# Two-layer compressed interaction network with softmax-weighted feature products, summed per sample

A Trainium2 kernel in raw Bass, and a series of changes to it. Each change is traced through the code, then its result is given.

The 512 samples by 32 channels are cut into 128 tiles of 128 rows, and `tiles_of` drives the same tile sequence on all five engines. The first layer runs ahead of the second (`EW_LEAD`, `SB_LEAD`), and its per-sample sums leave through the two slots of `ks`. For the second layer, the sync engine moves split bf16 operands through DRAM into `a_rep` and `q_st`, GpSimd builds `a_diag` and `v_st`, the tensor engine forms the softmax arguments in three `psA` banks, the scalar engine applies exp, and the vector engine normalises. Weighted sums go to `z_dram`, and a final phase multiplies them by `cw1`. Ordering between engines is by explicit semaphores, whose targets in the tile loop are computed from the tile number.

## The reference

~~~python
import numpy as np
import jax
import jax.numpy as jnp
def _softmax(x, axis=-1):
    return jax.nn.softmax(x, axis=axis)
def _gelu(x):
    return jax.nn.gelu(x, approximate=True)
def _silu(x):
    return jax.nn.silu(x)
def _sigmoid(x):
    return jax.nn.sigmoid(x)
def _layernorm(x, axis=-1, eps=1e-05):
    m = jnp.mean(x, axis=axis, keepdims=True)
    v = jnp.var(x, axis=axis, keepdims=True)
    return (x - m) / jnp.sqrt(v + eps)
def _scatter_add(tgt, idx, src, axis=0):
    return tgt.at[idx].add(src)
def _segment_sum(src, seg, n):
    return jax.ops.segment_sum(src, seg, n)
kernel_name = 'mk_rec_standalone_d1_rec_r8_5ce131'
def setup_inputs(seed: int=0):
    np.random.seed(seed)
    _w = jnp.asarray
    def _rec_inputs():
        import jax
        import jax.numpy as jnp
        _rk = jax.random.key(seed)
        r_inputs = -0.00171016 + 1.00035 * jax.random.normal(jax.random.fold_in(_rk, 1), (512, 40, 32), jnp.float32)
        return r_inputs
    r_inputs = _rec_inputs()
    def _L0_rec_setup():
        import jax, jax.numpy as jnp
        import numpy as np
        B, F0, K = (256, 40, 32)
        CIN_SIZE = [200, 200]
        def _cin(inputs, params):
            Bb, F0_, Kk = inputs.shape
            res = inputs
            outs = []
            for wq, wk, wv, cw in params:
                x0_wk = inputs * wk
                x0_wv = inputs * wv
                xi_wq = res * wq
                phi = jnp.einsum('bfk,bgk->bkfg', x0_wk, xi_wq)
                alpha = jax.nn.softmax(phi, axis=2)
                x = alpha * jnp.transpose(x0_wv, (0, 2, 1))[:, :, :, None]
                x = x.reshape(Bb, Kk, -1)
                out = jnp.einsum('bkc,cj->bjk', x, cw[0])
                outs.append(out)
                res = out
            cat = jnp.concatenate(outs, axis=1)
            return cat.sum(axis=-1)
        key = jax.random.key(seed)
        ks = jax.random.split(key, 1 + 4 * len(CIN_SIZE))
        field_num = [F0] + CIN_SIZE
        d = {'inputs': jax.random.normal(ks[0], (B, F0, K), dtype=jnp.float32)}
        for i in range(len(CIN_SIZE)):
            d[f'wq{i}'] = jax.random.normal(ks[1 + 4 * i], (1, field_num[i], K), dtype=jnp.float32) * 0.05
            d[f'wk{i}'] = jax.random.normal(ks[2 + 4 * i], (1, F0, K), dtype=jnp.float32) * 0.05
            d[f'wv{i}'] = jax.random.normal(ks[3 + 4 * i], (1, F0, K), dtype=jnp.float32) * 0.05
            lim = (6.0 / (F0 * field_num[i] + field_num[i + 1])) ** 0.5
            d[f'cw{i}'] = jax.random.uniform(ks[4 + 4 * i], (1, F0 * field_num[i], field_num[i + 1]), minval=-lim, maxval=lim, dtype=jnp.float32)
        return d
    _L0_rec_all = _L0_rec_setup()
    _L0_rec_in = {k: v for k, v in _L0_rec_all.items() if k in ('wq0', 'wk0', 'wv0', 'cw0', 'wq1', 'wk1', 'wv1', 'cw1')}
    del _L0_rec_all
    return {'r_inputs': r_inputs, 'L0_rec_wq0': _L0_rec_in['wq0'], 'L0_rec_wk0': _L0_rec_in['wk0'], 'L0_rec_wv0': _L0_rec_in['wv0'], 'L0_rec_cw0': _L0_rec_in['cw0'], 'L0_rec_wq1': _L0_rec_in['wq1'], 'L0_rec_wk1': _L0_rec_in['wk1'], 'L0_rec_wv1': _L0_rec_in['wv1'], 'L0_rec_cw1': _L0_rec_in['cw1']}
def reference(r_inputs, L0_rec_wq0, L0_rec_wk0, L0_rec_wv0, L0_rec_cw0, L0_rec_wq1, L0_rec_wk1, L0_rec_wv1, L0_rec_cw1):
    import jax
    import jax.numpy as jnp
    def _L0_rec_ref(inputs, wq0, wk0, wv0, cw0, wq1, wk1, wv1, cw1):
        import jax, jax.numpy as jnp
        import numpy as np
        B, F0, K = (256, 40, 32)
        CIN_SIZE = [200, 200]
        def _cin(inputs, params):
            Bb, F0_, Kk = inputs.shape
            res = inputs
            outs = []
            for wq, wk, wv, cw in params:
                x0_wk = inputs * wk
                x0_wv = inputs * wv
                xi_wq = res * wq
                phi = jnp.einsum('bfk,bgk->bkfg', x0_wk, xi_wq)
                alpha = jax.nn.softmax(phi, axis=2)
                x = alpha * jnp.transpose(x0_wv, (0, 2, 1))[:, :, :, None]
                x = x.reshape(Bb, Kk, -1)
                out = jnp.einsum('bkc,cj->bjk', x, cw[0])
                outs.append(out)
                res = out
            cat = jnp.concatenate(outs, axis=1)
            return cat.sum(axis=-1)
        return _cin(inputs, [(wq0, wk0, wv0, cw0), (wq1, wk1, wv1, cw1)])
    y = _L0_rec_ref(r_inputs, L0_rec_wq0, L0_rec_wk0, L0_rec_wv0, L0_rec_cw0, L0_rec_wq1, L0_rec_wk1, L0_rec_wv1, L0_rec_cw1)
    return y
_drawn_inputs = setup_inputs
def setup_inputs(seed=0):
    import zlib
    import numpy as np
    out = dict(_drawn_inputs(seed))
    spreads = {}
    factors = {'L0_rec_wq0': 8.0, 'L0_rec_wk0': 8.0, 'L0_rec_wq1': 64.0, 'L0_rec_wk1': 64.0}
    for name, (base, spread) in spreads.items():
        noise = np.random.default_rng([zlib.crc32(name.encode()), seed]).standard_normal(out[name].shape)
        drawn = base * np.exp(spread * noise) if base else spread * noise
        out[name] = jnp.asarray(drawn.astype(out[name].dtype))
    for name, factor in factors.items():
        out[name] = (out[name] * factor).astype(out[name].dtype)
    return out
~~~

## The kernel

This version passes the check below.

~~~python
import concourse.bass as bass
from concourse import mybir
from contextlib import ExitStack
B, F, K, J = 512, 40, 32, 200
G = J
P = 128
TILES = B * K // P
BT = P // K
KH = 16
U = P // KH
FA, FB = 5, 8
GU = 4
NA = 6
C0 = F * F
CH0 = 124
NCH0 = -(-C0 // CH0)
C1, CH1 = F * G, 125
NCH1 = C1 // CH1
CHUNKS = FA * 2
ARG_BANK = [0, 1, 2, 0, 1, 2, 0, 1, 2, 1]
ARG_BACK = [4, 2, 4, 3, 3, 3, 3, 3, 3, 2]
EW_LEAD, SB_LEAD = 3, 2
EW_STEPS, Q_STEPS = 8, 11
def cin_kernel(nc, x_rows, x_units, w_rows, wv_units, cw0, cw1, ident_d, diag_a, sum_f, bcast_k, sum_k, fb_mask, out):
    f32, bf16 = mybir.dt.float32, mybir.dt.bfloat16
    ALU, ACT, AX = mybir.AluOpType, mybir.ActivationFunctionType, mybir.AxisListType
    with ExitStack() as ctx:
        def sb(name, shape, dt=f32):
            return ctx.enter_context(nc.sbuf_tensor(name, shape, dt))
        def pb(name, shape):
            return ctx.enter_context(nc.psum_tensor(name, shape, f32))
        def sem(name):
            return ctx.enter_context(nc.semaphore(name))
        a_parts = nc.dram_tensor("a_parts", (3, P, TILES * F), bf16, kind="Internal").ap()
        q_parts = nc.dram_tensor("q_parts", (2, 5, P, G), bf16, kind="Internal").ap()
        z_dram = nc.dram_tensor("z_dram", (B, F, G), f32, kind="Internal").ap()
        xr = sb("xr", [P, TILES * F])
        xu = sb("xu", [P, 2, U * FA])
        w_sb = sb("w_sb", [P, 5, G])
        wvu = sb("wvu", [P, 2, FA])
        wv_mask = sb("wv_mask", [P, 2, FA, FB])
        fbm = sb("fbm", [P, FB])
        cw0_sb = sb("cw0_sb", [P, NCH0, J])
        big = sb("big", [P, NCH1, J])
        ident = sb("ident", [P, P])
        dga = sb("dga", [P, KH], bf16)
        ones_f = sb("ones_f", [P, 32])
        bck = sb("bck", [P, GU, P])
        ones_k = sb("ones_k", [P, 32])
        amx = sb("amx", [P, TILES])
        amn = sb("amn", [P, TILES])
        E = sb("E", [P, 2, FA, GU * G])
        a_rep = sb("a_rep", [NA * KH, 2, U * FA, FB], bf16)
        a_diag = sb("a_diag", [P, 2, U * FA, KH, FB], bf16)
        q_st = sb("q_st", [P, 2, U, G], bf16)
        q_out = sb("q_out", [P, 2, 5, G], bf16)
        v_st = sb("v_st", [P, 2, U, FA, 32])
        rS = sb("rS", [P, G])
        zS = sb("zS", [P, 2, 2 * G])
        ks = sb("ks", [BT, 2, J])
        s0 = sb("s0", [P, 10, F])
        s0m = sb("s0m", [P, 2])
        arg0 = sb("arg0", [P, C0])
        w0 = sb("w0", [P, C0])
        y0 = sb("y0", [P, C0])
        y0T = sb("y0T", [P, NCH0, P])
        o0 = sb("o0", [P, J])
        qf = sb("qf", [P, 4, G])
        a0, q0, v0, m0, t0, sum0, rec0 = (s0[:, n, :] for n in range(7))
        bigf = big[:].rearrange("p c j -> p (c j)")
        NX = TILES * F
        a1 = bigf[:, 0:NX]
        a_hi = bigf[:, NX:NX + NX // 2].bitcast(bf16)
        a_md = bigf[:, NX + NX // 2:2 * NX].bitcast(bf16)
        a_lo = bigf[:, 2 * NX:2 * NX + NX // 2].bitcast(bf16)
        psA = pb("psA", [P, 3, 512])
        psS = pb("psS", [P, 512])
        psB = pb("psB", [P, 512])
        psZ = pb("psZ", [P, 512])
        psM = pb("psM", [P, 2, 512])
        loaded = sem("loaded")
        loaded_x = sem("loaded_x")
        loaded_cw1 = sem("loaded_cw1")
        prep = sem("prep")
        a_split = sem("a_split")
        a_stored = sem("a_stored")
        mask_ready = sem("mask_ready")
        diag_zeroed = sem("diag_zeroed")
        a_loaded = sem("a_loaded")
        a_built = sem("a_built")
        v_built = sem("v_built")
        q_split = sem("q_split")
        q_stored = sem("q_stored")
        q_loaded = sem("q_loaded")
        arg_done = sem("arg_done")
        exp_done = sem("exp_done")
        sum_done = sem("sum_done")
        recip_done = sem("recip_done")
        spread_done = sem("spread_done")
        norm_done = sem("norm_done")
        z_done = sem("z_done")
        z_copied = sem("z_copied")
        z_stored = [sem(f"z_stored{h}") for h in range(2)]
        ew_step = sem("ew_step")
        prod0 = sem("prod0")
        arg0_done = sem("arg0_done")
        exp0_done = sem("exp0_done")
        recip0_done = sem("recip0_done")
        w0_done = sem("w0_done")
        y0_done = sem("y0_done")
        misc_done = sem("misc_done")
        misc_used = sem("misc_used")
        q_chain = sem("q_chain")
        q_read = sem("q_read")
        ks_stored = sem("ks_stored")
        z_loaded = sem("z_loaded")
        f_tr = sem("f_tr")
        f_cp = sem("f_cp")
        f_mm = sem("f_mm")
        f_out = sem("f_out")
        out_stored = sem("out_stored")
        block = ctx.enter_context(nc.Block())
        NLOOP = (TILES - 4) // 2
        def tiles_of(engine, body):
            with engine.Fori(0, NLOOP) as pair:
                for s in range(2):
                    body(pair * 2 + s, s, True, True, True)
            for t in range(2 * NLOOP, TILES):
                body(t, t % 2, t + EW_LEAD < TILES, t + SB_LEAD < TILES, t + 1 < TILES)
        N_CONST = 9
        @block.sync
        def _(sp):
            sp.dma_start(xr[:], x_rows).then_inc(loaded_x, 16)
            sp.dma_start(w_sb[:, 0:5, :], w_rows).then_inc(loaded_x, 16)
            for dst, src in ((ident[:], ident_d), (dga[:], diag_a), (ones_f[:], sum_f), (bck[:], bcast_k), (ones_k[:], sum_k),
                             (fbm[:], fb_mask), (wvu[:], wv_units)):
                sp.dma_start(dst, src).then_inc(loaded, 16)
            sp.dma_start(cw0_sb[0:CH0, 0:NCH0 - 1, :], cw0[0:CH0 * (NCH0 - 1)].rearrange("(c p) j -> p c j", p=CH0)).then_inc(loaded, 16)
            sp.dma_start(cw0_sb[0:C0 - CH0 * (NCH0 - 1), NCH0 - 1, :], cw0[CH0 * (NCH0 - 1):C0]).then_inc(loaded, 16)
            sp.wait_ge(a_split, 3)
            for n, part in enumerate((a_hi, a_md, a_lo)):
                sp.dma_start(a_parts[n], part).then_inc(a_stored, 16)
            sp.wait_ge(a_stored, 48)
            sp.dma_start(big[0:CH1], cw1.rearrange("(c p) j -> p c j", p=CH1)).then_inc(loaded_cw1, 16)
            def load_a(t, s, used=None):
                sp.dma_start(xu[:, s], x_units[:, bass.ds(t * U * FA, U * FA)]).then_inc(a_loaded, 16)
                for n, part in enumerate((0, 1, 2, 0, 1, 0)):
                    if n == 1 and used is not None:
                        sp.wait_ge(arg_done, used)
                    if n == 2 and used is not None:
                        sp.wait_ge(q_loaded, 128 * t)
                    if n == 3 and used is not None:
                        sp.wait_ge(ks_stored, 16 * (t - 1 + SB_LEAD))
                    src = a_parts[part, :, bass.ds(t * F, F)].rearrange("(u k) f -> k u f", k=KH)
                    sp.dma_start(a_rep[n * KH:(n + 1) * KH, s].rearrange("p (u a) b -> p u (a b)", u=U), src).then_inc(a_loaded, 16)
            def move_q(t, s):
                sp.wait_ge(q_split, t + 1)
                sp.dma_start(q_parts[s].rearrange("n p g -> p n g"), q_out[:, s]).then_inc(q_stored, 16)
                sp.wait_ge(q_stored, (t + 1) * 16)
                for n, part in enumerate((0, 0, 0, 1, 1, 2, 3, 4)):
                    src = q_parts[s, part].rearrange("(u k) g -> k u g", k=KH)
                    sp.dma_start(q_st[n * KH:(n + 1) * KH, s], src).then_inc(q_loaded, 16)
            load_a(0, 0)
            move_q(0, 0)
            def body(t, s, ew, sbk, nxt):
                if nxt:
                    sp.wait_ge(v_built, t)
                    load_a(t + 1, 1 - s, 2 * CHUNKS * t)
                    move_q(t + 1, 1 - s)
                if sbk:
                    sp.wait_ge(misc_used, 6 * (t + SB_LEAD + 1))
                    sp.dma_start(out[bass.ds((t + SB_LEAD) * BT, BT), 0:J], ks[:, s]).then_inc(ks_stored, 16)
                for h in range(2):
                    sp.wait_ge(z_copied, 2 * t + h + 1)
                    zd = z_dram[bass.ds(BT * t + 2 * h, 2)]
                    for fa in range(FA):
                        row = 32 * fa if fa < 4 else 96 + FB
                        sp.dma_start(zd[:, fa * FB:(fa + 1) * FB, :].rearrange("b f g -> f b g"),
                                     zS[row:row + FB, h].rearrange("f (b g) -> f b g", b=2)).then_inc(z_stored[h], 16)
            for t in range(SB_LEAD):
                sp.wait_ge(misc_used, 6 * (t + 1))
                if t:
                    sp.wait_ge(ks_stored, 16 * t)
                sp.dma_start(out[t * BT:(t + 1) * BT, 0:J], ks[:, t % 2]).then_inc(ks_stored, 16)
            tiles_of(sp, body)
            sp.wait_ge(ks_stored, 16 * TILES)
            for h in range(2):
                sp.wait_ge(z_stored[h], 16 * FA * TILES)
            zb = E[:].rearrange("p s a g -> p (s a g)")
            for n in range(B // P):
                if n:
                    sp.wait_ge(f_tr, n * NCH1 // 4)
                sp.dma_start(zb, z_dram[n * P:(n + 1) * P].rearrange("b f g -> b (f g)")).then_inc(z_loaded, 16)
            for n in range(B // P):
                sp.wait_ge(f_out, n + 1)
                sp.dma_start(out[n * P:(n + 1) * P, J:2 * J], w0[:, n * J:(n + 1) * J]).then_inc(out_stored, 16)
            sp.wait_ge(out_stored, 16 * (B // P))
        @block.tensor
        def _(pe):
            def arg_chunk(n, c, hs, s):
                fa, p = divmod(c, 2)
                bank = ARG_BANK[c]
                if not (isinstance(n, int) and n == 0 and c < 3):
                    pe.wait_ge(exp_done, n * CHUNKS + c - ARG_BACK[c] + 1)
                for j in range(2):
                    u = GU * hs + 2 * p + j
                    mm = nc.tensor.matmul(psA[:, bank, j * G:(j + 1) * G], a_diag[:, s, u * FA + fa].rearrange("p k b -> p (k b)"),
                                          q_st[:, s, u, :], start=True, stop=True)
                mm.then_inc(arg_done, 1)
            def group_ready(n, t, hs):
                if hs == 0:
                    pe.wait_ge(q_loaded, 16 * 8 * (t + 1))
                    pe.wait_ge(a_built, t + 1)
            def sums(i, e):
                pe.wait_ge(exp_done, (i + 1) * CHUNKS)
                pe.wait_ge(recip_done, i)
                for fa in range(FA):
                    for u in range(GU):
                        mm = nc.tensor.matmul(psS[32 * u:32 * u + 32, 0:G], ones_f[:], E[:, e, fa, u * G:(u + 1) * G],
                                              start=fa == 0, stop=fa == FA - 1)
                mm.then_inc(sum_done, 1)
            def spread(i, p):
                pe.wait_ge(recip_done, i + 1)
                pe.wait_ge(norm_done, 2 * i + p)
                for j in range(2):
                    mm = nc.tensor.matmul(psB[:, j * G:(j + 1) * G], bck[:, 2 * p + j, :], rS[:], start=True, stop=True)
                mm.then_inc(spread_done, 1)
            def ksum(i, b, h, s, e):
                pe.wait_ge(norm_done, 2 * i + b + 1)
                if b == 0:
                    pe.wait_ge(z_copied, i)
                for kh in range(2):
                    u = 2 * b + kh
                    for fa in range(FA):
                        q = min(fa, 3)
                        mm = nc.tensor.matmul(psZ[32 * q:32 * q + 32, b * G:(b + 1) * G], v_st[:, s, GU * h + u, fa, :],
                                              E[:, e, fa, u * G:(u + 1) * G],
                                              start=kh == 0 and fa < 4, stop=kh == 1 and fa != 3)
                if b == 1:
                    mm.then_inc(z_done, 1)
            def misc_free(T, j):
                if not (isinstance(T, int) and 6 * T + j < 2):
                    pe.wait_ge(misc_used, 6 * T + j - 1)
            def l0_transpose(T, j):
                if j == 0:
                    pe.wait_ge(y0_done, T + 1)
                misc_free(T, j)
                for c in range(4 * j, min(4 * j + 4, NCH0)):
                    n = min(CH0, C0 - c * CH0)
                    mm = nc.tensor.transpose(psM[0:n, j % 2, (c % 4) * P:(c % 4 + 1) * P], y0[:, c * CH0:c * CH0 + n], ident[:])
                mm.then_inc(misc_done, 1)
            def l0_product(T, c0, c1):
                if c0 == 0:
                    misc_free(T, 4)
                pe.wait_ge(misc_used, 6 * T + min((c1 - 1) // 4, 3) + 1)
                for c in range(c0, c1):
                    n = min(CH0, C0 - c * CH0)
                    mm = nc.tensor.matmul(psM[:, 0, 0:J], y0T[0:n, c, :], cw0_sb[0:n, c, :], start=c == 0, stop=c == NCH0 - 1)
                if c1 == NCH0:
                    mm.then_inc(misc_done, 1)
            def l0_ksum(T):
                misc_free(T, 5)
                pe.wait_ge(misc_used, 6 * T + 5)
                nc.tensor.matmul(psM[0:32, 1, 0:J], ones_k[:], o0[:], start=True, stop=True).then_inc(misc_done, 1)
            def body(t, s, ew, sbk, nxt):
                T = t + SB_LEAD
                for h in range(2):
                    i, e = 2 * t + h, h
                    args = nxt or h == 0
                    nh, ns = 1 - h, s if h == 0 else 1 - s
                    if args:
                        group_ready(i + 1, t + 1, nh)
                        for c in (0, 1):
                            arg_chunk(i + 1, c, nh, ns)
                    sums(i, e)
                    if args:
                        for c in (2, 3):
                            arg_chunk(i + 1, c, nh, ns)
                    if sbk and h == 0:
                        l0_transpose(T, 0)
                        l0_transpose(T, 1)
                    if sbk and h == 1:
                        l0_product(T, 6, NCH0)
                    spread(i, 0)
                    if args:
                        for c in (4, 5):
                            arg_chunk(i + 1, c, nh, ns)
                    if sbk and h == 0:
                        l0_transpose(T, 2)
                        l0_transpose(T, 3)
                    if sbk and h == 1:
                        l0_ksum(T)
                    if args:
                        for c in (6, 7):
                            arg_chunk(i + 1, c, nh, ns)
                    spread(i, 1)
                    ksum(i, 0, h, s, e)
                    if args:
                        for c in (8, 9):
                            arg_chunk(i + 1, c, nh, ns)
                    if sbk and h == 0:
                        l0_product(T, 0, 6)
                    ksum(i, 1, h, s, e)
            pe.wait_ge(loaded, 16 * N_CONST)
            for T in range(SB_LEAD):
                for j in range(4):
                    l0_transpose(T, j)
                l0_product(T, 0, NCH0)
                l0_ksum(T)
            group_ready(0, 0, 0)
            pe.wait_ge(diag_zeroed, 1)
            pe.wait_ge(v_built, 1)
            for c in range(CHUNKS):
                arg_chunk(0, c, 0, 0)
            def body_v(t, s, ew, sbk, nxt):
                if nxt:
                    pe.wait_ge(v_built, t + 1)
                else:
                    pe.wait_ge(v_built, TILES)
                body(t, s, ew, sbk, nxt)
            tiles_of(pe, body_v)
            zb = E[:].rearrange("p s a g -> p (s a g)")
            pe.wait_ge(loaded_cw1, 16)
            for n in range(B // P):
                pe.wait_ge(z_loaded, 16 * (n + 1))
                def product(r):
                    pe.wait_ge(f_cp, n * NCH1 // 4 + r + 1)
                    for c in range(4 * r, 4 * r + 4):
                        mm = nc.tensor.matmul(psZ[:, 0:J], y0T[0:CH1, (c % 8), :], big[0:CH1, c, :], start=c == 0, stop=c == NCH1 - 1)
                    mm.then_inc(f_mm, 1)
                for r in range(NCH1 // 4):
                    m = n * NCH1 // 4 + r
                    if m >= 2:
                        pe.wait_ge(f_cp, m - 1)
                    for c in range(4 * r, 4 * r + 4):
                        mm = nc.tensor.transpose(psM[0:CH1, r % 2, (c % 4) * P:(c % 4 + 1) * P], zb[:, c * CH1:(c + 1) * CH1], ident[:])
                    mm.then_inc(f_tr, 1)
                    if r == 0 and n:
                        pe.wait_ge(f_out, n)
                    if r:
                        product(r - 1)
                product(NCH1 // 4 - 1)
        @block.scalar
        def _(act):
            def exps(n, e, cs):
                for c in cs:
                    act.wait_ge(arg_done, n * CHUNKS + c + 1)
                    if c == 0 and not (isinstance(n, int) and n < 2):
                        act.wait_ge(z_done, n - 1)
                    nc.scalar.activation(E[:, e, c // 2, (c % 2) * 2 * G:(c % 2 + 1) * 2 * G], psA[:, ARG_BANK[c], 0:2 * G],
                                         ACT.Exp).then_inc(exp_done, 1)
            def exp0(T):
                act.wait_ge(arg0_done, T + 1)
                nc.scalar.activation(arg0[:], arg0[:], ACT.Exp).then_inc(exp0_done, 1)
            def chunk_copy(T, j):
                act.wait_ge(misc_done, 6 * T + j + 1)
                if j == 3:
                    nc.scalar.copy(y0T[0:C0 - CH0 * 12, 12, :], psM[0:C0 - CH0 * 12, 1, 0:P]).then_inc(misc_used, 1)
                else:
                    nc.scalar.copy(y0T[0:CH0, 4 * j:4 * j + 4, :].rearrange("p c n -> p (c n)"), psM[0:CH0, j % 2, :]).then_inc(misc_used, 1)
            def out_copy(T):
                act.wait_ge(misc_done, 6 * T + 5)
                if not (isinstance(T, int) and T == 0):
                    act.wait_ge(q_read, T)
                nc.scalar.copy(o0[:], psM[:, 0, 0:J]).then_inc(misc_used, 1)
            def ks_copy(T, s):
                act.wait_ge(misc_done, 6 * T + 6)
                if not (isinstance(T, int) and T < 2):
                    act.wait_ge(ks_stored, 16 * (T - 1))
                nc.scalar.copy(ks[:, s], psM[0:BT, 1, 0:J]).then_inc(misc_used, 1)
            def z_copy(t, h):
                act.wait_ge(z_done, 2 * t + h + 1)
                act.wait_ge(z_stored[h], 16 * FA * t)
                nc.scalar.copy(zS[:, h], psZ[:, 0:2 * G]).then_inc(z_copied, 1)
            def body(t, s, ew, sbk, nxt):
                T = t + SB_LEAD
                for h in range(2):
                    i = 2 * t + h
                    args = nxt or h == 0
                    e = 1 - h
                    if args:
                        exps(i + 1, e, (0, 1))
                    if args:
                        exps(i + 1, e, (2, 3))
                    if sbk and h == 0:
                        chunk_copy(T, 0)
                        chunk_copy(T, 1)
                    if sbk and h == 1:
                        out_copy(T)
                    if args:
                        exps(i + 1, e, (4, 5))
                    if sbk and h == 0:
                        chunk_copy(T, 2)
                        chunk_copy(T, 3)
                    if ew and h == 1:
                        exp0(t + EW_LEAD)
                    if sbk and h == 1:
                        ks_copy(T, s)
                    if args:
                        exps(i + 1, e, (6, 7))
                    if args:
                        exps(i + 1, e, (8, 9))
                    z_copy(t, h)
            for T in range(EW_LEAD):
                exp0(T)
                if T:
                    for j in range(4):
                        chunk_copy(T - 1, j)
                    out_copy(T - 1)
                    ks_copy(T - 1, T - 1)
            exps(0, 0, range(CHUNKS))
            tiles_of(act, body)
            for m in range(B // P * NCH1 // 4):
                act.wait_ge(f_tr, m + 1)
                if m >= 2:
                    act.wait_ge(f_mm, m - 1)
                nc.scalar.copy(y0T[0:CH1, 4 * (m % 2):4 * (m % 2) + 4, :].rearrange("p c n -> p (c n)"),
                               psM[0:CH1, m % 2, :]).then_inc(f_cp, 1)
        @block.gpsimd
        def _(pool):
            pool.wait_ge(loaded, 16 * N_CONST)
            nc.gpsimd.memset(v_st[:], 0.0).then_inc(mask_ready, 1)
            for kh in range(2):
                nc.gpsimd.tensor_tensor(wv_mask[:, kh], wvu[:, kh].unsqueeze(2).to_broadcast((P, FA, FB)),
                                        fbm[:].unsqueeze(1).to_broadcast((P, FA, FB)), ALU.mult).then_inc(mask_ready, 1)
            for s in range(2):
                pool.wait_ge(mask_ready, 3 + s)
                nc.gpsimd.tensor_copy(a_diag[NA * KH:P, s], dga[NA * KH:P].unsqueeze(1).unsqueeze(3).to_broadcast(
                    (2 * KH, U * FA, KH, FB))).then_inc(mask_ready, 1)
            pool.wait_ge(mask_ready, 5)
            nc.gpsimd.sem_inc(diag_zeroed, 1)
            def build(t, s):
                pool.wait_ge(a_loaded, 16 * (NA + 1) * (t + 1))
                if not (isinstance(t, int) and t < 2):
                    pool.wait_ge(arg_done, 2 * CHUNKS * (t - 1))
                nc.gpsimd.tensor_tensor(a_diag[0:NA * KH, s],
                                        a_rep[:, s].unsqueeze(2).to_broadcast((NA * KH, U * FA, KH, FB)),
                                        dga[0:NA * KH].unsqueeze(1).unsqueeze(3).to_broadcast((NA * KH, U * FA, KH, FB)),
                                        ALU.mult).then_inc(a_built, 1)
                if not (isinstance(t, int) and t < 2):
                    pool.wait_ge(z_done, 2 * (t - 1))
                xt = xu[:, s].rearrange("p (b h a) -> p h b a", h=2, a=FA)
                vt = v_st[:, s].rearrange("p (b h) a c -> p h b a c", h=2)
                for kh in range(2):
                    for lo, hi, col in ((0, 4, 0), (4, 5, FB)):
                        last = nc.gpsimd.tensor_tensor(vt[:, kh, :, lo:hi, col:col + FB],
                                                       xt[:, kh, :, lo:hi].unsqueeze(3).to_broadcast((P, U // 2, hi - lo, FB)),
                                                       wv_mask[:, kh, lo:hi].unsqueeze(1).to_broadcast((P, U // 2, hi - lo, FB)), ALU.mult)
                last.then_inc(v_built, 1)
            def product0(T):
                pool.wait_ge(ew_step, EW_STEPS * T + 3)
                if not (isinstance(T, int) and T == 0):
                    pool.wait_ge(y0_done, T)
                nc.gpsimd.tensor_tensor(arg0[:].rearrange("p (f g) -> p f g", f=F), a0.unsqueeze(2).to_broadcast((P, F, F)),
                                        q0.unsqueeze(1).to_broadcast((P, F, F)), ALU.mult).then_inc(prod0, 1)
            def weights0(T):
                pool.wait_ge(recip0_done, T + 1)
                nc.gpsimd.tensor_tensor(w0[:].rearrange("p (f g) -> p f g", f=F), v0.unsqueeze(2).to_broadcast((P, F, F)),
                                        rec0.unsqueeze(1).to_broadcast((P, F, F)), ALU.mult).then_inc(w0_done, 1)
            for T in range(EW_LEAD):
                product0(T)
                weights0(T)
            build(0, 0)
            def body(t, s, ew, sbk, nxt):
                if ew:
                    product0(t + EW_LEAD)
                if nxt:
                    build(t + 1, 1 - s)
                if ew:
                    weights0(t + EW_LEAD)
            tiles_of(pool, body)
        @block.vector
        def _(dve):
            def w(n, width):
                return w_sb[:, n, 0:width]
            dve.wait_ge(loaded_x, 32)
            x3 = xr[:].rearrange("p (t f) -> p t f", f=F)
            a3 = a1.rearrange("p (t f) -> p t f", f=F)
            v = nc.vector
            v.tensor_tensor(a3, x3, w(3, F).unsqueeze(1).to_broadcast((P, TILES, F)), ALU.mult).then_inc(prep, 1)
            dve.wait_ge(prep, 1)
            v.tensor_reduce(amx[:], a3, AX.X, ALU.max).then_inc(prep, 1)
            v.tensor_reduce(amn[:], a3, AX.X, ALU.min).then_inc(prep, 1)
            v.tensor_copy(a_hi, a1).then_inc(a_split, 1)
            dve.wait_ge(a_split, 1)
            v.tensor_tensor(a1, a1, a_hi, ALU.subtract).then_inc(prep, 1)
            dve.wait_ge(prep, 4)
            v.tensor_copy(a_md, a1).then_inc(a_split, 1)
            dve.wait_ge(a_split, 2)
            v.tensor_tensor(a1, a1, a_md, ALU.subtract).then_inc(prep, 1)
            dve.wait_ge(prep, 5)
            v.tensor_copy(a_lo, a1).then_inc(a_split, 1)
            def ew_small(T):
                if not (isinstance(T, int) and T == 0):
                    dve.wait_ge(y0_done, T)
                    dve.wait_ge(w0_done, T)
                x = xr[:, bass.ds(T * F, F)]
                v.tensor_tensor(a0, x, w(1, F), ALU.mult).then_inc(ew_step, 1)
                v.tensor_tensor(q0, x, w(0, F), ALU.mult).then_inc(ew_step, 1)
                v.tensor_tensor(v0, x, w(2, F), ALU.mult).then_inc(ew_step, 1)
                dve.wait_ge(ew_step, EW_STEPS * T + 3)
                v.tensor_reduce(s0m[:, 0:1], a0, AX.X, ALU.max).then_inc(ew_step, 1)
                v.tensor_reduce(s0m[:, 1:2], a0, AX.X, ALU.min).then_inc(ew_step, 1)
                dve.wait_ge(ew_step, EW_STEPS * T + 5)
                v.tensor_scalar(t0, q0, s0m[:, 0:1], None, ALU.mult).then_inc(ew_step, 1)
                dve.wait_ge(ew_step, EW_STEPS * T + 6)
                v.scalar_tensor_tensor(out=m0, in0=q0, scalar=s0m[:, 1:2], in1=t0, op0=ALU.mult, op1=ALU.max).then_inc(ew_step, 1)
            def ew_shift(T):
                dve.wait_ge(ew_step, EW_STEPS * T + 7)
                dve.wait_ge(prod0, T + 1)
                p3 = arg0[:].rearrange("p (f g) -> p f g", f=F)
                v.tensor_tensor(p3, p3, m0.unsqueeze(1).to_broadcast((P, F, F)), ALU.subtract).then_inc(arg0_done, 1)
            def ew_sum(T):
                dve.wait_ge(exp0_done, T + 1)
                v.tensor_reduce(sum0, arg0[:].rearrange("p (f g) -> p g f", f=F), AX.X, ALU.add).then_inc(ew_step, 1)
                dve.wait_ge(ew_step, EW_STEPS * T + 8)
                v.reciprocal(rec0, sum0).then_inc(recip0_done, 1)
            def ew_apply(T):
                dve.wait_ge(w0_done, T + 1)
                if not (isinstance(T, int) and T == 0):
                    dve.wait_ge(misc_done, 6 * T - 2)
                v.tensor_tensor(y0[:], arg0[:], w0[:], ALU.mult).then_inc(y0_done, 1)
            def q_parts_of(T, s):
                dve.wait_ge(misc_used, 6 * T + 6)
                if not (isinstance(T, int) and T < 2):
                    dve.wait_ge(q_stored, 16 * (T - 1))
                q, m, r, r2 = (qf[:, n, :] for n in range(4))
                at = Q_STEPS * T
                v.tensor_tensor(q, o0[:], w(4, G), ALU.mult).then_inc(q_chain, 1)
                dve.wait_ge(q_chain, at + 1)
                v.tensor_scalar(m, q, amx[:, bass.ds(T, 1)], None, ALU.mult).then_inc(q_chain, 1)
                v.tensor_copy(q_out[:, s, 0, :], q).then_inc(q_chain, 1)
                dve.wait_ge(q_chain, at + 3)
                v.scalar_tensor_tensor(out=m, in0=q, scalar=amn[:, bass.ds(T, 1)], in1=m, op0=ALU.mult, op1=ALU.max).then_inc(q_chain, 1)
                v.tensor_tensor(r, q, q_out[:, s, 0, :], ALU.subtract).then_inc(q_chain, 1)
                dve.wait_ge(q_chain, at + 5)
                v.tensor_copy(q_out[:, s, 3, :], m).then_inc(q_chain, 1)
                v.tensor_copy(q_out[:, s, 1, :], r).then_inc(q_chain, 1)
                dve.wait_ge(q_chain, at + 7)
                v.tensor_tensor(r2, m, q_out[:, s, 3, :], ALU.subtract).then_inc(q_chain, 1)
                v.tensor_tensor(r, r, q_out[:, s, 1, :], ALU.subtract).then_inc(q_chain, 1)
                dve.wait_ge(q_chain, at + 9)
                v.tensor_copy(q_out[:, s, 4, :], r2).then_inc(q_chain, 1)
                v.tensor_copy(q_out[:, s, 2, :], r).then_inc(q_chain, 1)
                dve.wait_ge(q_chain, at + 11)
                dve.sem_inc(q_split, 1)
                dve.sem_inc(q_read, 1)
            def recip(i):
                dve.wait_ge(sum_done, i + 1)
                dve.wait_ge(spread_done, 2 * i)
                v.reciprocal(rS[:], psS[:, 0:G]).then_inc(recip_done, 1)
            def normalise(i, p, e):
                dve.wait_ge(spread_done, 2 * i + p + 1)
                x = E[:, e, :, p * 2 * G:(p + 1) * 2 * G]
                v.tensor_tensor(x, x, psB[:, 0:2 * G].unsqueeze(1).to_broadcast((P, FA, 2 * G)), ALU.mult).then_inc(norm_done, 1)
            def body(t, s, ew, sbk, nxt):
                X, Q = t + EW_LEAD, t + SB_LEAD
                i = 2 * t
                if ew:
                    ew_small(X)
                recip(i)
                normalise(i, 0, 0)
                if ew:
                    ew_shift(X)
                normalise(i, 1, 0)
                recip(i + 1)
                normalise(i + 1, 0, 1)
                if ew:
                    ew_sum(X)
                normalise(i + 1, 1, 1)
                if sbk:
                    q_parts_of(Q, s)
                if ew:
                    ew_apply(X)
            for T in range(EW_LEAD):
                ew_small(T)
                ew_shift(T)
                ew_sum(T)
                ew_apply(T)
                if T:
                    q_parts_of(T - 1, T - 1)
            tiles_of(dve, body)
            for n in range(B // P):
                dve.wait_ge(f_mm, (n + 1) * NCH1 // 4)
                v.tensor_copy(w0[:, n * J:(n + 1) * J], psZ[:, 0:J]).then_inc(f_out, 1)
def kernel(r_inputs, L0_rec_wq0, L0_rec_wk0, L0_rec_wv0, L0_rec_cw0, L0_rec_wq1, L0_rec_wk1, L0_rec_wv1, L0_rec_cw1):
    import numpy as np
    import ml_dtypes
    import concourse.bacc as bacc
    from concourse.bass_utils import run_bass_kernel_spmd
    x = np.asarray(r_inputs)
    c = np.ascontiguousarray
    rows = x.transpose(0, 2, 1).reshape(TILES, P, F)
    x_rows = c(rows.transpose(1, 0, 2).reshape(P, TILES * F))
    x_units = c(x.reshape(TILES, BT, FA, FB, 2, KH).transpose(5, 3, 0, 1, 4, 2).reshape(P, TILES * U * FA))
    w_rows = np.zeros((P, 5, G), np.float32)
    for n, wt in enumerate((L0_rec_wq0, L0_rec_wk0, L0_rec_wv0, L0_rec_wk1, L0_rec_wq1)):
        wt = np.asarray(wt)[0].T
        w_rows[:, n, :wt.shape[1]] = np.tile(wt, (BT, 1))
    wv_units = c(np.asarray(L0_rec_wv1)[0].reshape(FA, FB, 2, KH).transpose(3, 1, 2, 0).reshape(P, 2, FA))
    p = np.arange(P)
    ident = np.eye(P, dtype=np.float32)
    diag_a = (p[:, None] % KH == np.arange(KH)).astype(np.float32)
    diag_a[NA * KH:] *= -1
    sum_f = (p[:, None] // FB == np.arange(32) % KH).astype(np.float32)
    bcast_k = np.zeros((P, GU, P), np.float32)
    for u in range(GU):
        bcast_k[32 * u + p // FB, u, p] = 1
    sum_k = (p[:, None] // K == np.arange(32)).astype(np.float32)
    fb_mask = (p[:, None] % FB == np.arange(FB)).astype(np.float32)
    arrays = {
        "x_rows": x_rows, "x_units": x_units, "w_rows": w_rows, "wv_units": wv_units,
        "cw0": c(np.asarray(L0_rec_cw0)[0]), "cw1": c(np.asarray(L0_rec_cw1)[0]),
        "ident_d": ident, "diag_a": diag_a.astype(ml_dtypes.bfloat16), "sum_f": sum_f, "bcast_k": bcast_k,
        "sum_k": sum_k, "fb_mask": fb_mask,
    }
    nc = bacc.Bacc("TRN2", target_bir_lowering=False, num_devices=1)
    args = {n: nc.dram_tensor(n, a.shape, mybir.dt.from_np(a.dtype), kind="ExternalInput").ap() for n, a in arrays.items()}
    out = nc.dram_tensor("out", (B, 2 * J), mybir.dt.float32, kind="ExternalOutput").ap()
    cin_kernel(nc, *args_in_order(args), out)
    r = run_bass_kernel_spmd(nc, [arrays], core_ids=[0])
    return r.results[0]["out"]
def args_in_order(args):
    return [args[n] for n in ("x_rows", "x_units", "w_rows", "wv_units", "cw0", "cw1", "ident_d", "diag_a", "sum_f",
                              "bcast_k", "sum_k", "fb_mask")]
~~~

## The check

Each version is built for the chip and then run in the instruction-level simulator with its race detector on. The run must end, and the outputs must be finite and agree with the reference within bounds. A version can fail by a data race (a PSUM bank conflict among them), a semaphore race, a deadlock, NaN or inf, wrong values, a read of memory that it has not written, or a refusal by the build. The simulator fills memory that was never written with NaN and refuses most reads of bytes that still belong to an earlier tile.

## Change 1, to the kernel above

~~~diff
--- before.py
+++ after.py
@@ -179,8 +179,6 @@
                                      zS[row:row + FB, h].rearrange("f (b g) -> f b g", b=2)).then_inc(z_stored[h], 16)
             for t in range(SB_LEAD):
                 sp.wait_ge(misc_used, 6 * (t + 1))
-                if t:
-                    sp.wait_ge(ks_stored, 16 * t)
                 sp.dma_start(out[t * BT:(t + 1) * BT, 0:J], ks[:, t % 2]).then_inc(ks_stored, 16)
             tiles_of(sp, body)
             sp.wait_ge(ks_stored, 16 * TILES)
~~~

The change removes the `ks_stored` wait between the two `ks` stores that the sync engine issues before its tile loop, so both may be in flight on one semaphore. Two things are to be checked: whether `ks_copy` for tile 2 overwrites `ks[:, 0]` only after the first store has fully landed, and whether every `ks_stored` target reached afterwards can be met only by the stores it names.

`ks_copy(2, 0)` runs in the scalar engine's body 0 at `h == 1`, behind `exps(2, 0, (0, 1))`, which waits for `arg_done` 21. That count needs `group_ready(2, 1, 0)`, so `a_built` 2, so `a_loaded` 224: all seven loads of tile 1. Loads n = 3 to 5 follow `sp.wait_ge(ks_stored, 16 * (t - 1 + SB_LEAD))`, where `load_a` has t = 1, so the target is 32.

Two stores add 32 in all, so that wait passes only when both have counted in full. The Trainium skill's "DMA: Bandwidth & Descriptors" states that only the full 16 of a DMA means that all its data has landed. At `a_loaded` 224 both four-row stores have landed, and the scalar wait for 16 finds 32.

In body t, t + 2 stores are issued when `load_a` waits for 16(t + 2), so that target needs them all. Store t + 2 needs `misc_used` 6(t + 3), so it follows `ks_copy` of tile t + 2. The removed line altered the prologue alone, and in trips 0 to 125 the target 16(t + 1) of `ks_copy` for tile t + 2 finds 16(t + 2). The closing wait for 2048 needs all 128 stores.

Verdict: it passes the check.

Result: the version passed the check.

## Change 2, to the kernel above

~~~diff
--- before.py
+++ after.py
@@ -122,7 +122,9 @@
         block = ctx.enter_context(nc.Block())
         NLOOP = (TILES - 4) // 2
         def tiles_of(engine, body):
-            with engine.Fori(0, NLOOP) as pair:
+            for t in range(2):
+                body(t, t, True, True, True)
+            with engine.Fori(1, NLOOP) as pair:
                 for s in range(2):
                     body(pair * 2 + s, s, True, True, True)
             for t in range(2 * NLOOP, TILES):
~~~

The change runs tiles 0 and 1 as unrolled bodies with Python integers before the loop in `tiles_of`, and starts `Fori` at 1. Two things are to be checked: whether every engine still visits each tile once, in order, with unchanged slots and semaphore targets, and whether the `isinstance` guards in `build` and `exps` that now see integers skip only waits that are already satisfied.

All five blocks call `tiles_of`: `sp`, `pe` through `body_v`, `act`, `pool` and `dve`. `NLOOP` is (128 - 4) // 2 = 62. The Python loop gives tiles 0 and 1 with `s` 0 and 1. `Fori(1, NLOOP)` runs pairs 1 to 61, tiles 2 to 123, with `s` equal to the tile's parity, and the last range gives 124 to 127. Each tile occurs once, in order, with the flags it had. Targets are arithmetic on `t`, and `load_a` tests `used is not None`, so `used` = 0 in tile 0 still takes the wait for `ks_stored` 32.

In body 0, `build(1, 1)` now skips `arg_done` >= 20 * 0 and `z_done` >= 2 * 0, and `exps(1, 1, ...)` skips `z_done` >= 0. A count is never below 0, so nothing is lost. `build(2, 0)` still waits for `arg_done` 20 and `z_done` 2, and `exps(2, 0, ...)` for `z_done` 1.

The other guards skip nothing: bodies call `ks_copy` and `q_parts_of` with tiles from 2, `product0` with tiles from 3 and `arg_chunk` with groups from 1.

Verdict: it passes the check.

Result: the version passed the check.

## Change 3, to the kernel above

~~~diff
--- before.py
+++ after.py
@@ -18,7 +18,7 @@
 NCH1 = C1 // CH1
 CHUNKS = FA * 2
 ARG_BANK = [0, 1, 2, 0, 1, 2, 0, 1, 2, 1]
-ARG_BACK = [4, 2, 4, 3, 3, 3, 3, 3, 3, 2]
+ARG_BACK = [4, 2, 3, 3, 3, 3, 3, 3, 3, 2]
 EW_LEAD, SB_LEAD = 3, 2
 EW_STEPS, Q_STEPS = 8, 11
 def cin_kernel(nc, x_rows, x_units, w_rows, wv_units, cw0, cw1, ident_d, diag_a, sum_f, bcast_k, sum_k, fb_mask, out):
~~~

The change lowers `ARG_BACK[2]` from 4 to 3, so the `exp_done` target that `arg_chunk` waits for at chunk 2 rises by one. Two things are to be checked: whether the new target still covers the last read of `psA` bank 2 before chunk 2 overwrites it, and whether the scalar engine can reach that target without work the tensor engine issues later.

`ARG_BANK` puts chunks 2, 5 and 8 in bank 2. Before chunk 2 of group n, the last user of that bank is chunk 8 of group n - 1, whose `ACT.Exp` read is increment 10(n - 1) + 9 = 10n - 1 of `exp_done`. The wait is `n * CHUNKS + c - ARG_BACK[c] + 1`: with 4 it asks for 10n - 1, with 3 for 10n. The new target includes the old read and the one after it, chunk 9 of group n - 1. Bank 2 is therefore still read before it is overwritten. For group 0 the guard `n == 0 and c < 3` skips the wait, and no earlier group exists.

The tensor engine has already waited for 10n when it reaches chunk 2. Chunk 1 of group n has `ARG_BACK[1]` = 2, target 10n + 1 - 2 + 1 = 10n. In `body`, `sums(i, e)` then stands between chunks 1 and 2 and waits for `(i + 1) * CHUNKS`, again 10n because n = i + 1. The raised target asks the scalar engine for nothing that earlier instructions on the same queue have not already obtained, so it adds no edge that could close a circle.

Verdict: it passes the check.

Result: the version passed the check.

## Change 4, on top of change 1

~~~diff
--- before.py
+++ after.py
@@ -18,7 +18,7 @@
 NCH1 = C1 // CH1
 CHUNKS = FA * 2
 ARG_BANK = [0, 1, 2, 0, 1, 2, 0, 1, 2, 1]
-ARG_BACK = [4, 2, 4, 3, 3, 3, 3, 3, 3, 2]
+ARG_BACK = [4, 2, 3, 3, 3, 3, 3, 3, 3, 2]
 EW_LEAD, SB_LEAD = 3, 2
 EW_STEPS, Q_STEPS = 8, 11
 def cin_kernel(nc, x_rows, x_units, w_rows, wv_units, cw0, cw1, ident_d, diag_a, sum_f, bcast_k, sum_k, fb_mask, out):
@@ -165,7 +165,8 @@
             def body(t, s, ew, sbk, nxt):
                 if nxt:
                     sp.wait_ge(v_built, t)
-                    load_a(t + 1, 1 - s, 2 * CHUNKS * t)
+                    load_a(t + 1, 1 - s)
+                    sp.wait_ge(arg_done, 2 * CHUNKS * t)
                     move_q(t + 1, 1 - s)
                 if sbk:
                     sp.wait_ge(misc_used, 6 * (t + SB_LEAD + 1))
~~~

The change lowers `ARG_BACK[2]` to 3, drops the waits inside `load_a` for later tiles, and waits for `arg_done` before `move_q`, with the prologue `ks_stored` wait already absent. Two things are to be checked: whether each `ks_stored` wait in `ks_copy` still proves that the store it names landed, and whether `q_loaded` targets in `group_ready` still separate one tile's loads from the next.

The sync engine issues store 0 of `ks` after `misc_used` 6 and store 1 after `misc_used` 12, with no `ks_stored` wait between them. Body 0 then calls `load_a(t + 1, 1 - s)` with `used` None, so its `ks_stored` wait is gone as well; the added `arg_done` wait has target 0 there. The first wait on `ks_stored` by any engine is the one in `ks_copy(2, 0)`, for 16, ahead of rewriting `ks[:, 0]`, the source of store 0.

No wait on that count separates the two stores, so either can carry it past 16. The Trainium skill's "DMA: Bandwidth & Descriptors" says that an HWDGE DMA (one issued from SP or ACT) on k engines has 16 - k added at once. Four rows give k = 4, and 12 + 12 = 24 already exceeds 16. This is a semaphore race. A chip would not be harmed, because the 16-engine loads that `ks_copy` depends on post their increments after the earlier writes.

From tile 1 on the `q_loaded` targets hold: tile t + 2's loads need `q_split` t + 3, which follows `spread(2t + 1, 1)` and so the tensor engine's wait for tile t + 1. For tile 0 the dropped wait had target 128, and tile 1's loads now follow only `q_stored` 32, counted by a 16-engine store issued behind tile 0's loads. The `ARG_BACK` edit repeats chunk 1's target.

Verdict: it fails with a semaphore race.

Result: the version failed with a semaphore race.

~~~text
SemaphoreRace: Activation (I-2682) waits for semaphore $135 ks_stored >= 16, which can be met by SP (I-88) (incremented it to 16) and also by SP (I-90) (incremented it to 32): on hardware the wait may pass after either.
~~~

## Change 5, to the kernel above

~~~diff
--- before.py
+++ after.py
@@ -165,7 +165,8 @@
             def body(t, s, ew, sbk, nxt):
                 if nxt:
                     sp.wait_ge(v_built, t)
-                    load_a(t + 1, 1 - s, 2 * CHUNKS * t)
+                    load_a(t + 1, 1 - s)
+                    sp.wait_ge(arg_done, 2 * CHUNKS * t)
                     move_q(t + 1, 1 - s)
                 if sbk:
                     sp.wait_ge(misc_used, 6 * (t + SB_LEAD + 1))
~~~

The change calls `load_a` without `used`, which drops its waits on `arg_done`, `q_loaded` and `ks_stored`, and places the `arg_done` wait before `move_q`. Two things are to be checked: whether `q_loaded` targets in `group_ready` can be met only by the tile they name, and whether successive `ks` stores remain ordered enough that each `ks_stored` target in `ks_copy` proves its store landed.

`group_ready` for tile t + 1 waits for `q_loaded` 128(t + 2). The loads of tile t + 2 need `q_split` t + 3, given by `q_parts_of` after `normalise(i + 1, 1, 1)`, which needs `spread(2t + 1, 1)`. The tensor engine issues that spread after this very `group_ready`, so later loads cannot meet the target. Tile 0's own target, 128, loses the wait for 128 that trip 0's `load_a` held; tile 1's loads still follow `q_stored` 32, counted by a 16-engine store issued behind tile 0's loads.

In the prologue, store 1 of `ks` is issued after `ks_stored` 16, so the target 16 in `ks_copy(2, 0)` names store 0 alone. Store 2 is issued in body 0 after `misc_used` 18, whose last increment is `ks_copy(2, 0)`, which waited for 16 only. With `used` None, no wait for 32 precedes the one in `ks_copy(3, 1)`, which rewrites `ks[:, 1]`, the source of store 1.

Stores 1 and 2 are thus unordered on `ks_stored`, and either can bring it past 32: a semaphore race. A chip would not be harmed: by the Trainium skill's "DMA: Bandwidth & Descriptors", the 16-engine `q_parts` store between them posts its increments after store 1's writes, and `q_stored` 32 is awaited.

Verdict: it fails with a semaphore race.

Result: the version failed with a semaphore race.

~~~text
SemaphoreRace: Activation (I-2827) waits for semaphore $135 ks_stored >= 32, which can be met by SP (I-91) (incremented it to 32) and also by SP (I-156) (incremented it to 48): on hardware the wait may pass after either.
~~~

## Change 6, on top of change 3

~~~diff
--- before.py
+++ after.py
@@ -179,8 +179,6 @@
                                      zS[row:row + FB, h].rearrange("f (b g) -> f b g", b=2)).then_inc(z_stored[h], 16)
             for t in range(SB_LEAD):
                 sp.wait_ge(misc_used, 6 * (t + 1))
-                if t:
-                    sp.wait_ge(ks_stored, 16 * t)
                 sp.dma_start(out[t * BT:(t + 1) * BT, 0:J], ks[:, t % 2]).then_inc(ks_stored, 16)
             tiles_of(sp, body)
             sp.wait_ge(ks_stored, 16 * TILES)
~~~

The change removes the `ks_stored` wait between the sync engine's two prologue stores of `ks`, leaving `load_a`'s `ks_stored` wait as the next one on that engine. Two things are to be checked: whether that wait completes before any path lets `ks_copy` for tile 2 rewrite `ks[:, 0]`, and whether `ks_copy`'s own target of 16 is sound with both stores outstanding.

After the two stores, body 0 of the sync engine runs `load_a(1, 1, 0)`. There `used` is 0, not None, so before load n = 3 it waits for `ks_stored` >= 16 * (1 - 1 + 2) = 32. `build(1, 1)` needs `a_loaded` 224, which is 7 loads of 16 for each of tiles 0 and 1, so it includes loads 3 to 5 behind that wait. `a_built` 2 then opens `group_ready(2, 1, 0)`, chunk 0 of group 2 raises `arg_done` to 21, and `exps(2, 0, (0, 1))` precedes `ks_copy(2, 0)` on the scalar queue. No path to that copy avoids the sync wait.

Each store moves four rows on four DMA engines, so 12 of its 16 are added at once, and two stores give 24 before any row lands. A count of 16 alone would not prove store 0. The sync wait does: 32 is the full count of both stores, and store 2 is issued only after `ks_copy(2, 0)`. With `a_loaded` at 224 both stores have landed, `ks_stored` is 32, and the scalar target of 16 is met with `ks[:, 0]` already read out.

Verdict: it passes the check.

Result: the version passed the check.
